# A change to a kernel

A Trainium2 kernel in Tile for eight cores. Each change is traced through the code before it is run; then its result is given, and at the end why.

## The inputs

From the reference program:

~~~python
kernel_name = 'mk_early_fusion_d1_tok_img1024_r4_cbb99f'
~~~

The reference program's inputs, by name, type and shape, before any split over the cores:

~~~text
x: bfloat16 [8, 3, 128, 128]
txt: bfloat16 [8, 128, 256]
L0_tok_ln1_g: bfloat16 [768]
L0_tok_ln1_b: bfloat16 [768]
L0_tok_W: bfloat16 [768, 256]
L0_tok_b: bfloat16 [256]
L0_tok_ln2_g: bfloat16 [256]
L0_tok_ln2_b: bfloat16 [256]
L0_attn_norm_g: bfloat16 [256]
L0_attn_norm_b: bfloat16 [256]
L0_attn_Wq: bfloat16 [256, 1024]
L0_attn_Wkv: bfloat16 [256, 2048]
L0_attn_q_scale: bfloat16 [64]
L0_attn_k_scale: bfloat16 [64]
L0_attn_null_kv: bfloat16 [16, 4, 64]
L0_attn_Wout: bfloat16 [1024, 256]
L0_ffn_W_up: bfloat16 [1024, 256]
L0_ffn_W_down: bfloat16 [256, 1024]
L0_ffn_W_q: bfloat16 [512, 256]
L0_ffn_keys: bfloat16 [4, 64, 2, 64]
L0_ffn_down_embed: bfloat16 [1024, 256]
L0_ffn_up_embed: bfloat16 [1024, 256]
~~~

## The kernel

This version passes the check below. Parts that the changes do not touch are left out, as marked.

~~~python
import math
import concourse.bass as bass
import concourse.tile as tile
from concourse import mybir
from concourse.replica_groups import get_cc_xor_peer_info
F32 = mybir.dt.float32
BF = mybir.dt.bfloat16
AF = mybir.ActivationFunctionType
OP = mybir.AluOpType
AX = mybir.AxisListType
PSUM = bass.MemoryType.PSUM
EPS = 1e-5
LN2 = math.log(2.0)
def input_shard_spec():
    s = ("core_a", "core_b", "hbm")
    return {"x": (s, None, None, None), "txt": (s, None, None)}
def kernel(tc, ins, outs):
    nc = tc.nc
    PE, V, A, G, SP = nc.tensor, nc.vector, nc.scalar, nc.gpsimd, nc.sync
    out = outs[0]
    with tc.tile_pool(name="cp", bufs=1) as cp:
        ps_cm = tc.tile_pool(name="ps", bufs=1, space=PSUM)
        pp = ps_cm.__enter__()
        def sb(shape, dt, name):
            return cp.tile(shape, dt, name=name)
        def s1(dt=F32):
            return pp.tile([128, 512 if dt == F32 else 1024], dt, name="s1", tag="s1", bufs=2)
        def d2(dt=F32):
            return pp.tile([128, 2, 512 if dt == F32 else 1024], dt, name="d2", tag="d2", bufs=3)
        def mm(o, l, r, start, stop, **kw):
            return PE.matmul(o, lhsT=l, rhs=r, start=start, stop=stop, **kw)
        A.preload_act_table_set("natural_log_exp_and_others")
        stage = sb([32, 128], BF, "stage")
        V.memset(stage[:], 0.0)
        V.memset(stage[0:1, 48:49], 1.0)
        V.memset(stage[0:1, 112:113], 1.0)
        stage2 = sb([32, 128], BF, "stage2")
        V.memset(stage2[:], 0.0)
        stage3 = sb([32, 128], BF, "stage3")
        V.memset(stage3[:], 0.0)
        xn = sb([128, 3, 128], BF, "xn")
        SP.dma_start(out=xn[:], in_=ins["x"][0].rearrange("c p w -> p c w"))
        txt = sb([128, 256], BF, "txtsb")
        A.dma_start(out=txt[:], in_=ins["txt"][0])
        A.dma_start(out=stage2[0:2, :], in_=ins["L0_attn_norm_g"].rearrange("(k p) -> k p", p=128))
        A.dma_start(out=stage2[2:4, :], in_=ins["L0_attn_norm_b"].rearrange("(k p) -> k p", p=128))
        wt = sb([128, 16, 256], BF, "wt")
        for hb in (0, 64):
            SP.dma_start(out=wt[hb : hb + 48], in_=ins["L0_tok_W"].rearrange("(f q) e -> q f e", q=48))
        wkv = sb([128, 2, 2048], BF, "wkv")
        wkv_ap = ins["L0_attn_Wkv"].rearrange("(k p) e -> p k e", p=128)
        SP.dma_start(out=wkv[:, :, 0:1024], in_=wkv_ap[:, :, 0:1024])
        for r0, n in ((0, "L0_tok_ln1_b"), (16, "L0_tok_ln1_g")):
            SP.dma_start(
                out=stage[r0 : r0 + 16, :].rearrange("p (a b) -> p a b", a=2)[:, :, 0:48],
                in_=ins[n].rearrange("(f q) -> f q", q=48).unsqueeze(1).to_broadcast([16, 2, 48]),
            )
        for hb in (0, 64):
            SP.dma_start(out=wt[hb + 48 : hb + 49, 0], in_=ins["L0_tok_b"][:].unsqueeze(0))
        wq = sb([128, 2, 1024], BF, "wq")
        SP.dma_start(out=wq[:], in_=ins["L0_attn_Wq"].rearrange("(k p) e -> p k e", p=128))
        g2b = sb([64, 2, 256], BF, "g2b")
        for i, n in enumerate(("L0_tok_ln2_g", "L0_tok_ln2_b")):
            SP.dma_start(out=g2b[:, i], in_=ins[n][:].partition_broadcast(64))
        qs_ap, ks_ap = ins["L0_attn_q_scale"][:], ins["L0_attn_k_scale"][:]
        nullk = sb([2, 1024], BF, "nullk")
        vimg = sb([66, 16, 65], BF, "vimg")
        null_ap = ins["L0_attn_null_kv"].rearrange("h (n i) d -> i n h d", i=2)
        SP.dma_start(out=nullk[:].rearrange("n (h d) -> n h d", h=16), in_=null_ap[0])
        SP.dma_start(out=stage3[0:1, :].rearrange("p (a b) -> p a b", a=2), in_=qs_ap.unsqueeze(0).unsqueeze(0).to_broadcast([1, 2, 64]))
        SP.dma_start(out=stage3[1:2, :].rearrange("p (a b) -> p a b", a=2), in_=ks_ap.unsqueeze(0).unsqueeze(0).to_broadcast([1, 2, 64]))
        keys = sb([128, 2, 128], BF, "keys")
        SP.dma_start(out=keys[:], in_=ins["L0_ffn_keys"].rearrange("h k p n -> (h k) (p n)").rearrange("(t q) c -> q t c", q=128))
        wqf = sb([128, 4, 256], BF, "wqf")
        SP.dma_start(out=wqf[:], in_=ins["L0_ffn_W_q"].rearrange("(a p) d -> p a d", p=128))
        SP.dma_start(out=wkv[:, :, 1024:2048], in_=wkv_ap[:, :, 1024:2048])
        SP.dma_start(out=vimg[64:66, :, 0:64], in_=null_ap[1])
        wout = sb([128, 8, 256], BF, "wout")
        SP.dma_start(out=wout[:], in_=ins["L0_attn_Wout"].rearrange("(k p) e -> p k e", p=128))
        ue = sb([128, 8, 256], BF, "ue")
        SP.dma_start(out=ue[:], in_=ins["L0_ffn_up_embed"].rearrange("(a p) d -> p a d", p=128))
        deT = sb([128, 2, 1024], BF, "deT")
        SP.dma_start_transpose(out=deT[:], in_=ins["L0_ffn_down_embed"][:, :])
        wupT = sb([128, 2, 1024], BF, "wupT")
        SP.dma_start_transpose(out=wupT[:], in_=ins["L0_ffn_W_up"][:, :])
        wdT = sb([128, 8, 256], BF, "wdT")
        SP.dma_start_transpose(out=wdT[:], in_=ins["L0_ffn_W_down"][:, :])
        def vset(*a):
            with tc.high_priority():
                V.memset(*a)
        evx = sb([128, 8, 256], BF, "evx")
        evi = sb([32, 8, 512], BF, "evi")
        b16 = sb([128, 128], F32, "b16")
        vset(b16[:], 1.0)
        b16v = b16[:].rearrange("p (a b) -> p a b", a=8)
        G.affine_select(out=b16v, in_=b16v, pattern=[[-16, 8], [0, 16]], compare_op=OP.is_ge, fill=0.0, base=0, channel_multiplier=1)
        G.affine_select(out=b16v, in_=b16v, pattern=[[16, 8], [0, 16]], compare_op=OP.is_ge, fill=0.0, base=15, channel_multiplier=-1)
        ident = sb([128, 128], BF, "ident")
        vset(ident[:], 1.0)
        G.affine_select(out=ident[:], in_=ident[:], pattern=[[-1, 128]], compare_op=OP.is_equal, fill=0.0, base=0, channel_multiplier=1)
        xr = sb([128, 8, 64], BF, "xr")
        vset(xr[:], 0.0)
        ind = sb([128, 160], BF, "ind")
        vset(ind[:], 0.0)
        vset(ind[0:64, 32:33], 1.0)
        vset(ind[64:128, 33:34], 1.0)
        rinvx = sb([128, 2, 130], BF, "rinvx")
        vset(rinvx[:], 0.0)
        rinvi = sb([128, 64], BF, "rinvi")
        vset(rinvi[:], 0.0)
        hcol = sb([16, 2], F32, "hcol")
        G.iota(hcol[:, 0:1], pattern=[[0, 1]], base=0, channel_multiplier=1, allow_small_or_imprecise_dtypes=True)
        lb = sb([16, 2], F32, "lb")
        V.tensor_scalar(out=lb[:, 0:1], in0=hcol[:, 0:1], scalar1=0.5 * LN2, scalar2=8 * LN2 + 3 * LN2 + 0.5 * LN2, op0=OP.mult, op1=OP.add)
        vset(lb[:, 1:2], 8 * LN2)
        indT = sb([128, 8, 2, 64], BF, "indT")
        G.memset(indT[:], 1.0)
        G.affine_select(out=indT[:], in_=indT[:], pattern=[[-2, 8], [-1, 2], [0, 64]], compare_op=OP.is_equal, fill=0.0, base=0, channel_multiplier=1)
        lbi = sb([32, 2], F32, "lbi")
        G.iota(lbi[:, 0:1], pattern=[[0, 1]], base=0, channel_multiplier=1, allow_small_or_imprecise_dtypes=True)
        V.tensor_scalar(out=lbi[:, 1:2], in0=lbi[:, 0:1], scalar1=0.5 * LN2, scalar2=3.5 * LN2, op0=OP.mult, op1=OP.add)
        vset(lbi[0:16, 1:2], 8 * LN2)
        dtx = sb([128, 194], BF, "dtx")
        dim = sb([128, 66], BF, "dim")
        for t in (dtx[:], dim[:]):
            G.iota(t[:, 0:64].rearrange("p (a b) -> p a b", a=2), pattern=[[1, 2], [2, 32]], base=2, channel_multiplier=0, allow_small_or_imprecise_dtypes=True)
            G.iota(t[:, 64:66], pattern=[[1, 2]], base=0, channel_multiplier=0, allow_small_or_imprecise_dtypes=True)
        G.iota(dtx[:, 66:194], pattern=[[1, 128]], base=66, channel_multiplier=0, allow_small_or_imprecise_dtypes=True)
        for blk in range(4):
            dv = dim[blk * 32 : blk * 32 + 32, 0:64].rearrange("p (a b) -> p a b", a=2)
            G.affine_select(out=dv, in_=dv, pattern=[[-1, 2], [-2, 32]], compare_op=OP.is_ge, fill=-1e30, base=blk % 2, channel_multiplier=2)
        sel = sb([128, 8, 194], BF, "sel")
        G.memset(sel[:], 1.0)
        for hb in (0, 64):
            G.affine_select(out=sel[hb : hb + 64], in_=sel[hb : hb + 64], pattern=[[-1, 8], [0, 194]], compare_op=OP.is_equal, fill=0.0, base=0, channel_multiplier=1)
        for r in (32, 96):
            G.tensor_copy(out=sel[r : r + 1], in_=dtx[r : r + 1].unsqueeze(1).to_broadcast([1, 8, 194]))
        mlt = sb([128, 3, 128], BF, "mlt")
        mrt = sb([128, 2, 64], BF, "mrt")
        G.memset(mlt[:], 1.0)
        vset(mrt[:], 0.0)
        for hb in (0, 64):
            G.affine_select(out=mlt[hb : hb + 64, 0:2], in_=mlt[hb : hb + 64, 0:2], pattern=[[64, 2], [-1, 128]], compare_op=OP.is_equal, fill=0.0, base=0, channel_multiplier=1)
            iv = mlt[hb : hb + 64, 2, 0:64].rearrange("p (a b) -> p a b", a=2)
            G.affine_select(out=iv, in_=iv, pattern=[[-1, 2], [-2, 32]], compare_op=OP.is_equal, fill=0.0, base=0, channel_multiplier=1)
            G.memset(mlt[hb : hb + 1, 0, 64:128], 1.0)
            G.memset(mlt[hb : hb + 1, 0, 0:1], 0.0)
            G.memset(mlt[hb : hb + 64, 2, 64:66], 0.0)
            G.affine_select(out=mrt[hb : hb + 64, 0], in_=mrt[hb : hb + 64, 0], pattern=[[1, 64]], compare_op=OP.is_ge, fill=-1e30, base=0, channel_multiplier=-1)
            iv = mrt[hb : hb + 64, 1].rearrange("p (a b) -> p a b", a=2)
            G.affine_select(out=iv, in_=iv, pattern=[[1, 2], [2, 32]], compare_op=OP.is_ge, fill=-1e30, base=0, channel_multiplier=-1)
        mrx = sb([128, 64], BF, "mrx")
        G.tensor_copy(out=mrx[:], in_=mrt[:, 0])
        for hb in (0, 64):
            G.memset(mrx[hb : hb + 1], -1e30)
        indTq = sb([128, 8, 2, 64], BF, "indTq")
        G.memset(indTq[:], 1.0)
        G.affine_select(out=indTq[:], in_=indTq[:], pattern=[[-2, 8], [-1, 2], [0, 64]], compare_op=OP.is_equal, fill=0.0, base=-16, channel_multiplier=1)
        dab = sb([128, 194], BF, "dab")
        G.tensor_copy(out=dab[:], in_=dtx[:])
        ql = sb([128, 2, 128], BF, "ql")
        vset(ql[:], 1.0)
        vset(ql[:, 1, 0:64], -1e28)
        for hb in (0, 64):
            dv = dab[hb : hb + 64, 66:194].rearrange("p (a b) -> p a b", a=2)
            G.affine_select(out=dv, in_=dv, pattern=[[0, 2], [-1, 64]], compare_op=OP.is_ge, fill=-1e30, base=0, channel_multiplier=1)
            for a in range(2):
                own, other = (ql[hb : hb + 64, a, k * 64 : k * 64 + 64] for k in (a, 1 - a))
                G.affine_select(out=own, in_=own, pattern=[[-1, 64]], compare_op=OP.is_equal, fill=0.0, base=0, channel_multiplier=1)
                G.affine_select(out=other, in_=other, pattern=[[0, 64]], compare_op=OP.is_equal, fill=0.0, base=-63, channel_multiplier=1)
        mpt = [sb([128, 128], BF, "mpt%d" % g) for g in range(4)]
        mpi = [sb([128, 128], BF, "mpi%d" % g) for g in range(4)]
        for g in range(4):
            vset(mpt[g][:], 0.0)
            vset(mpt[g][:, 32:33], 1.0)
            vset(mpt[g][:, 96:97], 1.0)
            vset(mpi[g][:], 0.0)
            vset(mpi[g][0:64, 32:33], 1.0)
            vset(mpi[g][64:128, 96:97], 1.0)
        hm = sb([128, 2], F32, "hm")
        vset(hm[:], 0.0)
        vset(hm[0:64, 0:1], 1.0)
        vset(hm[64:128, 1:2], 1.0)
        ident2 = sb([128, 64], BF, "ident2")
        G.tensor_copy(out=ident2[0:64], in_=ident[0:64, 0:64])
        G.tensor_copy(out=ident2[64:128], in_=ident[64:128, 64:128])
        xT = sb([128, 2, 194], BF, "xT")
        vset(xT[:, :, 64:66], 0.0)
        xnT = sb([128, 2, 192], BF, "xnT")
        def ln_stats(h, n, P, key, two=False):
            st = sb([P, 6], F32, "st" + key)
            V.bn_stats(out=st[:], in_=h)
            mv = sb([P, 2], F32, "mv" + key)
            V.bn_aggr(out=mv[:], in_=st[:])
            vv = sb([P, 2], F32, "vv" + key)
            k = 2 if two else 1
            V.tensor_scalar(out=vv[:, 0:1], in0=mv[:, 1:2], scalar1=1.0, scalar2=EPS, op0=OP.mult, op1=OP.add)
            if two:
                V.tensor_scalar(out=vv[:, 1:2], in0=mv[:, 1:2], scalar1=1.0 + EPS, scalar2=EPS * EPS, op0=OP.mult, op1=OP.add)
            lv = sb([P, 2], F32, "lv" + key)
            A.activation(out=lv[:, 0:k], in_=vv[:, 0:k], func=AF.Ln)
            r = sb([P, 2], F32, "r" + key)
            A.activation(out=r[:, 0:k], in_=lv[:, 0:k], func=AF.Exp, scale=-0.5)
            return mv, r
        def ln_apply(o, h, mv, r):
            V.tensor_scalar(out=o, in0=h, scalar1=mv[:, 0:1], scalar2=r, op0=OP.subtract, op1=OP.mult)
        vec = sb([128, 64], F32, "vec")
        gb = sb([128, 32], BF, "gb")
        qraw = sb([128, 8, 192], BF, "qraw")
        kraw = sb([128, 8, 194], BF, "kraw")
        sq = sb([128, 8, 192], BF, "sq")
        sk = sb([128, 8, 194], BF, "sk")
        qhat = sb([128, 8, 192], BF, "qhat")
        khat = sb([128, 8, 194], BF, "khat")
        vtxt = sb([128, 16, 65], BF, "vtxt")
        vset(vimg[:, :, 64:65], 1.0)
        vset(vtxt[:, :, 64:65], 1.0)
        kT = sb([128, 4, 64], BF, "kT")
        kbd = sb([128, 4, 128], BF, "kbd")
        kc = sb([128, 4, 16, 64], BF, "kc")
        wqT = sb([128, 2, 512], BF, "wqT")
        def bn(h, P, key):
            st = sb([P, 6], F32, "st" + key)
            V.bn_stats(out=st[:], in_=h)
            mv = sb([P, 2], F32, "mv" + key)
            V.bn_aggr(out=mv[:], in_=st[:])
            return mv
        def bn_var(mv, P, key, two):
            vv = sb([P, 2], F32, "vv" + key)
            V.tensor_scalar(out=vv[:, 0:1], in0=mv[:, 1:2], scalar1=1.0, scalar2=EPS, op0=OP.mult, op1=OP.add)
            if two:
                V.tensor_scalar(out=vv[:, 1:2], in0=mv[:, 1:2], scalar1=1.0 + EPS, scalar2=EPS * EPS, op0=OP.mult, op1=OP.add)
            return vv
        def bn_rs(vv, P, key, k):
            lv = sb([P, 2], F32, "lv" + key)
            A.activation(out=lv[:, 0:k], in_=vv[:, 0:k], func=AF.Ln)
            r = sb([P, 2], F32, "r" + key)
            A.activation(out=r[:, 0:k], in_=lv[:, 0:k], func=AF.Exp, scale=-0.5)
            return r
        def norm_apply(h, mv, r, P, key):
            res = []
            for i in range(2):
                o = sb([P, 256], BF, "xx%s%d" % (key, i))
                ln_apply(o[:], h, mv, r[:, i : i + 1])
                res.append(o)
            return res
        def norm_tpose(srcs, P):
            t = s1(BF)
            for i, src in enumerate(srcs):
                for k in range(2):
                    j = 2 * i + k
                    PE.transpose(t[:, j * 128 : j * 128 + P], src[:, k * 128 : k * 128 + 128], ident[0:P, 0:P])
            return t
        def norm_evac(t, P, col, ncol):
            A.copy(out=xT[:, :, col : col + P], in_=t[:, 0:256].rearrange("p (k c) -> p k c", k=2)[:, :, 0:P])
            for k in range(2):
                i = t[:, 256 + k * 128 : 256 + k * 128 + P]
                g, b = vec[:, 32 + k : 33 + k], vec[:, 34 + k : 35 + k]
                if P == 64 and k == 0:
                    V.tensor_scalar(out=xnT[:, k, ncol : ncol + P], in0=i, scalar1=g, scalar2=b, op0=OP.mult, op1=OP.add)
                else:
                    A.activation(out=xnT[:, k, ncol : ncol + P], in_=i, func=AF.Identity, scale=g, bias=b)
        def proj(o, w, src, c, cs):
            for k in range(2):
                mm(o, w[:, k, c * 128 : c * 128 + 128], src[:, k, cs], k == 0, k == 1)
        def rowsums(o, s, cs, r=0, first=True, last=True):
            for c in range(8):
                mm(o, ind[:, 32 - r - 2 * c : 160 - r - 2 * c], s[:, c, cs], first and c == 0, last and c == 7)
        def rsq(o, ssp, n, key):
            ssb = sb([16, 192], F32, "ssb" + key)
            V.tensor_scalar(out=ssb[:, 0:n], in0=ssp[0:16, 0:n], scalar1=1e-24, scalar2=65536.0, op0=OP.max, op1=OP.mult)
            A.activation(out=ssb[:, 0:n], in_=ssb[:, 0:n], func=AF.Ln)
            for dst, lo, hi, qi in o:
                A.activation(out=dst, in_=ssb[:, lo:hi], func=AF.Exp, scale=-0.5, bias=lb[:, qi : qi + 1])
        def spread(o, rinv, c, sel=None):
            mm(o, (sel or indT)[:, c].rearrange("p a b -> p (a b)"), rinv, True, True)
        def hats(hat, raw, t, qi):
            V.scalar_tensor_tensor(out=hat, in0=t, scalar=vec[:, qi : qi + 1], in1=raw, op0=OP.mult, op1=OP.mult)
        def vproj(stream, half, t):
            P, c0, dst = (128, 66, vtxt) if stream == "x" else (64, 0, vimg)
            for k in range(2):
                mm(t[0:P, :], xT[:, k, c0 : c0 + P], wkv[:, k, 1024 + half * 512 : 1536 + half * 512], k == 0, k == 1)
            return lambda: A.copy(out=dst[0:P, half * 8 : half * 8 + 8, 0:64], in_=t[0:P, :].rearrange("p (h d) -> p h d", h=8))
        def u_query():
            return (
                (lambda j: wqf[:, j % 4, (j // 4) * 128 : (j // 4) * 128 + 128]),
                (lambda q: wqT[:, q].rearrange("q (h p n) -> q p h n", h=4, p=2)))
        def wpair(*units, later=False):
            t = d2(BF)
            def unit(i, j0=0, j1=8):
                for j in range(j0, j1):
                    PE.transpose(t[:, i, j * 128 : j * 128 + 128], units[i][0](j), ident[:])
            if not later:
                for i in range(len(units)):
                    unit(i)
            def evac(copy, *n):
                for k in n:
                    o = units[k // 2][1](k % 2)
                    i = t[:, k // 2, (k % 2) * 512 : (k % 2) * 512 + 512]
                    if len(o.shape) == 4:
                        i = i.rearrange("q (p h n) -> q p h n", h=4, p=2)
                    copy(out=o, in_=i)
            evac.unit = unit
            return evac
        ENG = mybir.EngineType
        front = tc.manual_schedule(engines={ENG.PE, ENG.DVE, ENG.Activation, ENG.Pool})
        prio = tc.high_priority()
        prio.__enter__()
        front.__enter__()
        sst = sb([128, 2, 8], F32, "sst")
        xsq = sb([128, 3, 128], F32, "xsq")
        wu = d2()
        def warm(n):
            for i in range(n):
                mm(wu[:, 0, 0:256], ident[:], txt[:], True, True)
        warm(3)
        A.activation(out=xsq[:], in_=xn[:], func=AF.Square)
        V.tensor_reduce(out=sst[:, 0], in_=xn[:].rearrange("p c (w q) -> p w c q", q=16), axis=AX.XY, op=OP.add)
        V.tensor_reduce(out=sst[:, 1], in_=xsq[:].rearrange("p c (w q) -> p w c q", q=16), axis=AX.XY, op=OP.add)
        stp = wu[:, 1]
        mm(stp[:, 0:16], b16[:], sst[:].rearrange("p a b -> p (a b)"), True, True)
        m2 = sb([128, 2, 8], F32, "m2")
        V.tensor_scalar_mul(m2[:].rearrange("p a b -> p (a b)"), stp[:, 0:16], 1.0 / 768)
        var = sb([128, 8], F32, "var")
        V.tensor_tensor(out=var[:], in0=m2[:, 0], in1=m2[:, 0], op=OP.mult)
        V.scalar_tensor_tensor(out=var[:], in0=m2[:, 1], scalar=EPS, in1=var[:], op0=OP.add, op1=OP.subtract)
        V.tensor_scalar_max(var[:], var[:], EPS)
        rs1 = sb([128, 8], F32, "rs1")
        A.activation(out=rs1[:], in_=var[:], func=AF.Ln)
        A.activation(out=rs1[:], in_=rs1[:], func=AF.Exp, scale=-0.5)
        mvx = bn(txt[:], 128, "x")
        vvx = bn_var(mvx, 128, "x", True)
        nmr = sb([128, 8], F32, "nmr")
        V.scalar_tensor_tensor(out=nmr[:], in0=m2[:, 0], scalar=-1.0, in1=rs1[:], op0=OP.mult, op1=OP.mult)
        for w in range(8):
            o = xr[:, w, 0:48].rearrange("p (q c) -> p c q", c=3)
            i = xn[:, :, w * 16 : w * 16 + 16]
            if w % 4 == 3:
                A.activation(out=o, in_=i, func=AF.Identity, scale=rs1[:, w : w + 1], bias=nmr[:, w : w + 1])
            else:
                V.tensor_scalar(out=o, in0=i, scalar1=rs1[:, w : w + 1], scalar2=nmr[:, w : w + 1], op0=OP.mult, op1=OP.add)
            if w == 3:
                rx = bn_rs(vvx, 128, "x", 2)
        warm(13)
        sm = s1(BF)
        PE.transpose(sm[:, 0:32], stage2[:], ident[0:32, 0:32])
        PE.transpose(sm[:, 32:64], stage[:], ident[0:32, 0:32])
        V.tensor_copy(out=vec[:, 32:64], in_=sm[:, 0:32])
        V.tensor_copy(out=gb[:], in_=sm[:, 32:64])
        tp = s1(BF)
        for w in range(4):
            PE.transpose(tp[:, w * 128 : w * 128 + 128], xr[:, 2 * w : 2 * w + 2].rearrange("p a b -> p (a b)"), ident[:])
        xx = norm_apply(txt[:], mvx, rx, 128, "x")
        xg = sb([128, 8, 4, 16], BF, "xg")
        for w in range(4):
            V.tensor_tensor(
                out=xg[:, :, w],
                in0=tp[:, w * 128 : w * 128 + 128].rearrange("p (h f) -> p h f", h=8),
                in1=gb[:, 16:32].unsqueeze(1).to_broadcast([128, 8, 16]), op=OP.mult,
            )
        xgv = xg[:].rearrange("p h w f -> p (h w) f")
        V.tensor_tensor(out=xgv, in0=xgv, in1=gb[:, 0:16].unsqueeze(1).to_broadcast([128, 32, 16]), op=OP.add)
        norm_evac(norm_tpose(xx, 128), 128, 66, 64)
        warm(4)
        kx = d2()
        for c in range(8):
            proj(kx[:, c // 4, (c % 4) * 128 : (c % 4) * 128 + 128], wkv, xT, c, slice(66, 194))
        for b in range(2):
            A.copy(out=kraw[:, b * 4 : b * 4 + 4, 66:194], in_=kx[:, b].rearrange("p (c n) -> p c n", c=4))
            kr = kraw[:, b * 4 : b * 4 + 4, 66:194]
            V.tensor_tensor(out=sk[:, b * 4 : b * 4 + 4, 66:194], in0=kr, in1=kr, op=OP.mult)
        yp = wu[:, 1]
        for f in range(16):
            for par in range(2):
                K = 49 if f == 0 else 48
                mm(yp[par * 32 : par * 32 + 32, 0:256], xgv[par * 64 : par * 64 + K, :, f], wt[par * 64 : par * 64 + K, f], f == 0, f == 15)
        def qcopy(b):
            A.copy(out=qraw[:, b * 4 : b * 4 + 4, 64:192], in_=qx[:, b].rearrange("p (c n) -> p c n", c=4))
        def qsquare(b):
            qr = qraw[:, b * 4 : b * 4 + 4, 64:192]
            V.tensor_tensor(out=sq[:, b * 4 : b * 4 + 4, 64:192], in0=qr, in1=qr, op=OP.mult)
        def khx(b, o):
            hats(khat[:, b * 4 : b * 4 + 4, 66:194], kraw[:, b * 4 : b * 4 + 4, 66:194], o.rearrange("p (c n) -> p c n", c=4), 1)
        def qhx(b, o):
            hats(qhat[:, b * 4 : b * 4 + 4, 64:192], qraw[:, b * 4 : b * 4 + 4, 64:192], o.rearrange("p (c n) -> p c n", c=4), 0)
        nk = s1()
        for c in range(8):
            mm(nk[:, c * 2 : c * 2 + 2], nullk[:, c * 128 : c * 128 + 128], ident[0:2, 0:2], True, True)
        A.copy(out=kraw[:, :, 64:66], in_=nk[:, 0:16].rearrange("p (c n) -> p c n", c=8))
        km = s1(BF)
        PE.transpose(km[:, 256:288], stage3[:], ident[0:32, 0:32])
        for i in range(2):
            PE.transpose(km[:, i * 128 : i * 128 + 128], keys[:, i], ident[:])
        A.copy(out=kT[:].rearrange("p h k -> p (h k)"), in_=km[:, 0:256])
        y = yp[0:64, 0:256]
        mvt = bn(y, 64, "t2")
        vvt = bn_var(mvt, 64, "t2", False)
        rt = bn_rs(vvt, 64, "t2", 1)
        himg = sb([64, 256], F32, "himg")
        V.scalar_tensor_tensor(out=himg[:], in0=y, scalar=mvt[:, 0:1], in1=g2b[:, 0], op0=OP.subtract, op1=OP.mult)
        V.tensor_tensor(out=sk[:, :, 64:66], in0=kraw[:, :, 64:66], in1=kraw[:, :, 64:66], op=OP.mult)
        V.tensor_copy(out=vec[:, 0:32], in_=km[:, 256:288])
        eq = wpair(u_query())
        eq(A.copy, 0, 1)
        qx = d2()
        for c in range(8):
            proj(qx[:, c // 4, (c % 4) * 128 : (c % 4) * 128 + 128], wq, xnT, c, slice(64, 192))
        ssk = s1()
        rowsums(ssk[:, 0:130], sk, slice(64, 194))
        V.scalar_tensor_tensor(out=himg[:], in0=himg[:], scalar=rt[:, 0:1], in1=g2b[:, 1], op0=OP.mult, op1=OP.add)
        mvi = bn(himg[:], 64, "ai")
        vvi = bn_var(mvi, 64, "ai", True)
        ri = bn_rs(vvi, 64, "ai", 2)
        qcopy(0)
        rsq([(rinvx[0:16, 1, 0:130], 0, 130, 1)], ssk, 130, "kx")
        vxt = d2()
        vx = [vproj("x", i, vxt[:, i]) for i in range(2)]
        xi = [sb([64, 256], BF, "xi%d" % i) for i in range(2)]
        ti = []
        for i in range(2):
            ti.append(s1(BF))
            ln_apply(xi[i][:], himg[:], mvi, ri[:, i : i + 1])
            for k in range(2):
                PE.transpose(ti[i][:, k * 128 : k * 128 + 64], xi[i][:, k * 128 : k * 128 + 128], ident[0:64, 0:64])
        A.copy(out=xT[:, :, 0:64], in_=ti[0][:, 0:256].rearrange("p (k c) -> p k c", k=2)[:, :, 0:64])
        qcopy(1)
        qsquare(0)
        for k in range(2):
            V.tensor_scalar(out=xnT[:, k, 0:64], in0=ti[1][:, k * 128 : k * 128 + 64], scalar1=vec[:, 32 + k : 33 + k], scalar2=vec[:, 34 + k : 35 + k], op0=OP.mult, op1=OP.add)
        vx[0]()
        vx[1]()
        hkq = d2()
        def spread4(o, rinv, b, n, sel=None):
            for c in range(4):
                spread(o[:, c * n : c * n + n], rinv, b * 4 + c, sel)
        spread4(hkq[:, 0], rinvx[:, 1, 2:130], 0, 128)
# ... lines 437 to 443 left out
        ki, qi_ = (kqi[:, i].rearrange("p (c n) -> p c n", c=8) for i in range(2))
        A.activation(out=sk[:, :, 0:64], in_=ki, func=AF.Square)
        A.activation(out=sq[:, :, 0:64], in_=qi_, func=AF.Square)
        qsquare(1)
        khx(0, hkq[:, 0])
# ... lines 449 to 454 left out
        A.copy(out=kraw[:, :, 0:64], in_=ki)
# ... lines 456 to 459 left out
        V.tensor_scalar(out=ssbi[:], in0=ssi[0:32, 0:64], scalar1=1e-24, scalar2=65536.0, op0=OP.max, op1=OP.mult)
        A.activation(out=ssbi[:], in_=ssbi[:], func=AF.Ln)
        A.activation(out=rinvi[0:32], in_=ssbi[:], func=AF.Exp, scale=-0.5, bias=lbi[:, 1:2])
        nh = s1()
        for c in range(8):
# ... lines 465 to 468 left out
        A.copy(out=qraw[:, :, 0:64], in_=qi_)
# ... lines 470 to 472 left out
        def image_hat(b, o, qi):
            hat, raw = ((qhat, qraw), (khat, kraw))[qi]
            cs = slice(b * 4, b * 4 + 4)
            hats(hat[:, cs, 0:64], raw[:, cs, 0:64], o[:, (1 - qi) * 256 : (1 - qi) * 256 + 256].rearrange("p (c n) -> p c n", c=4), qi)
# ... lines 477 to 498 left out
        def att_max(g):
            t = d2()
            first = g == 0
            def image():
                for c2 in range(2):
                    for b in range(2):
                        rr = slice(b * 64, b * 64 + 64)
                        mm(t[rr, c2, 388:454], ident2[rr], dim[rr], not first, False, **kw)
                for c2 in range(2):
                    for b in range(2):
                        c = g * 2 + c2
                        rr = slice(b * 64, b * 64 + 64)
                        mm(t[rr, c2, 388:454], qhat[rr, c, 0:64], khat[rr, c, 0:66], False, True, **kw)
            if not first:
                image()
            tv = [t[:, b, 0:388].rearrange("p (c n) -> p c n", c=2) for b in range(2)]
# ... lines 515 to 518 left out
            for c2 in range(2):
                for b in range(2):
                    c = g * 2 + c2
                    rr = slice(b * 64, b * 64 + 64)
                    mm(t[:, b, c2 * 194 : c2 * 194 + 194], qhat[rr, c, 64:192], khat[rr, c, :], False, not first, **kw)
            if first:
                image()
            return t
        def att_red(g, t):
            mi = cp.tile([128, 2], F32, name="mi", bufs=2)
            V.tensor_reduce(out=mi[:], in_=t[:, :, 388:454], axis=AX.X, op=OP.max, negate=True)
            V.tensor_reduce(
                out=mpt[g][:].rearrange("p (b c) -> p b c", b=2)[:, :, g * 2 : g * 2 + 2],
                in_=t[:, :, 0:388].rearrange("p b (c n) -> p b c n", c=2), axis=AX.X, op=OP.max, negate=True)
            V.tensor_tensor(
                out=mpi[g][:].rearrange("p (b c) -> p b c", b=2)[:, :, g * 2 : g * 2 + 2],
                in0=mi[:].unsqueeze(1).to_broadcast([128, 2, 2]), in1=hm[:].unsqueeze(2).to_broadcast([128, 2, 2]), op=OP.mult)
        def att_mt(g, n=0):
            t = s1()
            for i in range(n):
                mm(t[:, 192:448], ident[:], txt[:], True, True)
            mm(t[:, 0:64], mpi[g][:], ident2[:], True, False, **kw)
            mm(t[:, 64:192], mpt[g][:], ident[:], False, True, **kw)
            mT = cp.tile([128, 192], BF, name="mT", bufs=2)
            V.tensor_copy(out=mT[:], in_=t[:, 0:192])
            mTs[g] = mT
        def att_exp(g):
            mT = mTs[g]
            for c2 in range(2):
# ... lines 548 to 558 left out
                for b in range(2):
                    h = 2 * c + b
                    sl = 2.0 ** (-(h + 1) / 2)
                    A.activation(out=pim[:, h], in_=t[0:66, b, 0:192], func=AF.Exp, scale=sl)
                    A.activation(out=ptx[:, h], in_=t[:, b, 192:320], func=AF.Exp, scale=sl)
        os_ = [sb([128, 6, 64], BF, "os%d" % i) for i in range(2)]
        def att_av(g):
            o = s1()
            for hh in range(4):
                h = g * 4 + hh
                sl = slice(hh * 65, hh * 65 + 65)
                mm(o[:, sl], pim[:, h, 64:192], vimg[:, h], True, False, **kw)
                mm(o[:, sl], ptx[:, h], vtxt[:, h], False, True, **kw)
            for hh in range(4):
                h = g * 4 + hh
                mm(o[hh // 2 * 64 : hh // 2 * 64 + 64, 260 + hh % 2 * 65 : 325 + hh % 2 * 65], pim[:, h, 0:64], vimg[:, h], True, True, **kw)
            return o
        def att_fin(g, o, parts=((0, 6),)):
            ov = o[:, 0:390].rearrange("p (h d) -> p h d", h=6)
            rz = cp.tile([128, 6], F32, name="rz", bufs=2)
            V.reciprocal(out=rz[:], in_=ov[:, :, 64])
            for a, b in parts:
                V.tensor_tensor(out=os_[g % 2][:, a:b], in0=ov[:, a:b, 0:64], in1=rz[:, a:b].unsqueeze(2).to_broadcast([128, b - a, 64]), op=OP.mult)
        def att_tt(g, copy, wide=False, i0=0, i1=3):
            tt = d2(BF)[:, 0] if wide else s1(BF)
            for i in range(i0, i1):
                h0 = (4, 0, 2)[i]
                PE.transpose(tt[:, i * 128 : i * 128 + 128], os_[g % 2][:, h0 : h0 + 2].rearrange("p h d -> p (h d)"), ident[:])
            copy(out=oT[:, g, i0 * 128 : i1 * 128], in_=tt[:, i0 * 128 : i1 * 128])
        def att_out(g, i):
            for j in range(2):
                c0 = (128 + j * 128, j * 64)[i]
                mm(hp[i], oT[:, g, c0 : c0 + 128], wout[:, g * 2 + j], g + j == 0, g + j == 4)
# ... lines 592 to 613 left out
        att_tt(0, A.copy, wide=True)
# ... lines 615 to 625 left out
        att_tt(3, V.tensor_copy, wide=True, i0=1)
# ... lines 627 to 629 left out
        att_tt(3, A.copy, i1=1)
# ... lines 631 to 639 left out
        x2T = sb([128, 2, 256], BF, "x2T")
        V.tensor_tensor(out=h2x[:], in0=hp[0], in1=txt[:], op=OP.add)
        stfx = sb([128, 6], F32, "stfx")
        V.bn_stats(out=stfx[:], in_=h2x[:])
        mvfx = sb([128, 2], F32, "mvfx")
        V.bn_aggr(out=mvfx[:], in_=stfx[:])
        vvfx = bn_var(mvfx, 128, "fx", False)
        rfx = bn_rs(vvfx, 128, "fx", 1)
        V.tensor_tensor(out=h2i[:], in0=hp[1][0:64], in1=himg[:], op=OP.add)
        ln_apply(x2x[:], h2x[:], mvfx, rfx[:, 0:1])
        stfi = sb([64, 6], F32, "stfi")
        V.bn_stats(out=stfi[:], in_=h2i[:])
# ... lines 652 to 654 left out
        V.tensor_copy(out=x2T[:, :, 128:256], in_=t[:, 0:256].rearrange("p (k c) -> p k c", k=2))
        mvfi = sb([64, 2], F32, "mvfi")
        V.bn_aggr(out=mvfi[:], in_=stfi[:])
        vvfi = bn_var(mvfi, 64, "fi", False)
        rfi = bn_rs(vvfi, 64, "fi", 1)
        ln_apply(x2i[:], h2i[:], mvfi, rfi[:, 0:1])
        qT = sb([128, 4, 192], BF, "qT")
# ... lines 662 to 665 left out
        A.copy(out=qT[:, :, 64:192], in_=tq[:].rearrange("p (c n) -> p c n", c=4))
        dx = sb([128, 1024], BF, "dx")
        di = sb([128, 1024], BF, "di")
        def dproj(c0, t, b):
            for k in range(2):
                mm(t[:, b, :], x2T[:, k, c0 : c0 + 128], deT[:, k, b * 512 : b * 512 + 512], k == 0, k == 1)
        def devac(dst, t, b):
            A.copy(out=dst[:, b * 512 : b * 512 + 512], in_=t[:, b])
# ... lines 674 to 690 left out
        A.copy(out=qT[:, :, 0:64], in_=tqi[:, 0:256].rearrange("p (c n) -> p c n", c=4))
# ... lines 692 to 699 left out
        def topk_tiles(nh, key):
            return [sb([128, nh] + d, F32, n + key) for d, n in (([16], "x16"), ([16], "ys"), ([2, 28], "cand"))] + [sb([128, nh], F32, n + key) for n in ("nmx", "thr")]
        def topk_max(T, sim, h):
            x16, ys = T[0:2]
            V.max(out=x16[:, h, 0:8], in_=sim[:, h * 128 : h * 128 + 16])
            V.max(out=x16[:, h, 8:16], in_=sim[:, h * 128 + 16 : h * 128 + 64])
            V.max(out=ys[:, h, 0:8], in_=sim[:, h * 128 + 64 : h * 128 + 128])
        def topk_cand(T, nh):
            x16, ys, cand = T[0:3]
            xg2 = x16[:].rearrange("p h (g i) -> p h g i", g=2)
            for o, i0, i1, nj in ((0, 0, 2, 8), (16, 2, 8, 2)):
                n = i1 - i0
                V.tensor_tensor(
                    out=cand[:, :, :, o : o + n * nj].rearrange("p h g (i j) -> p h g i j", i=n),
                    in0=xg2[:, :, :, i0:i1].unsqueeze(4).to_broadcast([128, nh, 2, n, nj]),
                    in1=ys[:, :, 0:nj].unsqueeze(2).unsqueeze(2).to_broadcast([128, nh, 2, n, nj]), op=OP.add)
        def topk_best(T, nh):
            for h in range(nh):
                V.max(out=T[1][:, h, 8:16], in_=T[2][:, h].rearrange("p a b -> p (a b)"))
        def topk_nmx(T):
            V.tensor_scalar_mul(T[3][:], T[1][:, :, 8], -1.0)
        def topk_size(T):
            V.tensor_reduce(out=T[4][:], in_=T[1][:], axis=AX.X, op=OP.max, apply_absolute_value=True)
        def topk_thr(T):
            V.scalar_tensor_tensor(out=T[4][:], in0=T[4][:], scalar=-4e-6, in1=T[1][:, :, 15], op0=OP.mult, op1=OP.add)
        def rest_arg(top, nh, key, eng):
            cand, s8, nmx = top[2], top[1][:, :, 8:16], top[3]
            arg = sb([128, nh, 36], F32, "arg" + key)
            nb = nmx[:].unsqueeze(2)
            eng.tensor_tensor(out=arg[:, :, 0:8], in0=s8, in1=nb.to_broadcast([128, nh, 8]), op=OP.add)
            eng.tensor_tensor(out=arg[:, :, 8:36], in0=cand[:, :, 1], in1=nb.to_broadcast([128, nh, 28]), op=OP.add)
            return arg
        def rest_exp(arg, nh, key):
            ex = sb([128, nh, 36], F32, "ex" + key)
            A.activation(out=ex[:], in_=arg[:], func=AF.Exp)
            return ex
        def zsum(ex, nh, key):
            z = sb([128, nh], F32, "z" + key)
            V.tensor_reduce(out=z[:], in_=ex[:, :, 0:8], axis=AX.X, op=OP.add)
            return z
        def recip(z, nh, key):
            rz = sb([128, nh], F32, "rzf" + key)
            V.reciprocal(out=rz[:], in_=z[:])
            return rz
        def chosen(top, nh, key):
            cand, s8 = top[2], top[1][:, :, 8:16]
            hi = sb([128, nh, 28], F32, "hi" + key)
            V.tensor_tensor(out=hi[:], in0=cand[:, :, 1], in1=s8[:, :, 7:8].to_broadcast([128, nh, 28]), op=OP.is_ge)
            return hi
        def rest(hi, ex, rz, d, nh, key):
            rd = sb([128, nh], F32, "rd" + key)
            V.tensor_tensor(out=rd[:], in0=rz[:], in1=d[:, 1023:1024].to_broadcast([128, nh]), op=OP.mult)
            G.tensor_tensor(out=hi[:], in0=hi[:], in1=ex[:, :, 8:36], op=OP.mult)
            G.tensor_tensor(out=hi[:], in0=hi[:], in1=rd[:].unsqueeze(2).to_broadcast([128, nh, 28]), op=OP.mult)
        def scores(key, s):
            t = d2()
            for b in range(2):
                if key == "x":
                    mm(t[:, b, :], qT[:, s, 64:192], kc[:, s].rearrange("p x y -> p (x y)")[:, b * 512 : b * 512 + 512], True, True)
                else:
                    for hh in range(2):
                        h = 2 * s + hh
                        mm(t[hh * 64 : hh * 64 + 64, b, :], qT[:, h, 0:64], kc[:, h].rearrange("p x y -> p (x y)")[:, b * 512 : b * 512 + 512], True, True)
            return t
        es, ws = {}, {}
        def expo(t, top, key, s):
            e = sb([128, 1024], BF, "e%s%d" % (key, s))
            A.activation(out=e[:].rearrange("p (b n) -> p b n", b=2), in_=t[:], func=AF.Exp, bias=top[3][:, s : s + 1])
            es[key, s] = e
        def pick(t, top, d, key, s, b0=0, b1=2):
            if (key, s) not in ws:
                ws[key, s] = sb([128, 1024], BF, "w%s%d" % (key, s))
            V.scalar_tensor_tensor(
                out=ws[key, s][:].rearrange("p (b n) -> p b n", b=2)[:, b0:b1], in0=t[:, b0:b1], scalar=top[4][:, s : s + 1],
                in1=d[:].rearrange("p (b n) -> p b n", b=2)[:, b0:b1], op0=OP.is_ge, op1=OP.mult)
        def mult(key, s, eng, c0=0, c1=1024):
            w = ws[key, s][:, c0:c1]
            eng.tensor_tensor(out=w, in0=w, in1=es[key, s][:, c0:c1], op=OP.mult)
        def silu(**k):
            return A.activation(func=AF.Silu, **k)
        act = sb([128, 8, 192], BF, "act")
        def upproj(q):
            t = s1()
            for j in range(2):
                a = q * 2 + j
                for k in range(2):
                    mm(t[:, j * 192 : j * 192 + 192], wupT[:, k, a * 128 : a * 128 + 128], x2T[:, k, 64:256], k == 0, k == 1)
            return t
        def upact(q, t):
            silu(out=act[:, q * 2 : q * 2 + 2], in_=t[:, 0:384].rearrange("p (c n) -> p c n", c=2))
        def dense(f, cs, P, a0, a1):
            for a in range(a0, a1):
                mm(f[0:P, 0:256], act[:, a, cs], wdT[:, a], a == 0, False, skip_group_check=True)
        def hisum(key, hi):
            v = sb([128, 1], F32, "vsum" + key)
            silu(out=hi[:], in_=hi[:], accum_out=v[:])
            G.tensor_copy(out=vm[key][:, 127:128], in_=v[:])
        def wsilu(key, s, rz, c0=0, c1=1024):
            w = ws[key, s][:, c0:c1]
            silu(out=w, in_=w, scale=rz[:, s : s + 1])
        def outer(key, s, fx16, fy):
            e = sb([128, 1024], BF, "e%s%d" % (key, s))
            G.tensor_tensor(
                out=e[:].rearrange("p (x y) -> p x y", x=16), in0=fx16.unsqueeze(2).to_broadcast([128, 16, 64]),
                in1=fy.unsqueeze(1).to_broadcast([128, 16, 64]), op=OP.mult)
            es[key, s] = e
# ... lines 806 to 815 left out
        for h in (2, 3):
            A.activation(out=e3f[:, h - 2, 0:16], in_=simx[:, h * 128 : h * 128 + 16], func=AF.Exp, bias=nm3[:, h - 2, 0:1])
            A.activation(out=e3f[:, h - 2, 16:80], in_=simx[:, h * 128 + 64 : h * 128 + 128], func=AF.Exp, bias=nm3[:, h - 2, 1:2])
        for b in range(2):
            devac(di, tdi, b)
# ... lines 821 to 832 left out
        V.tensor_tensor(out=nmi[:, :, 0], in0=topi[0][:, :, 0], in1=topi[0][:, :, 8], op=OP.max)
# ... lines 834 to 846 left out
        for h in range(2):
            A.activation(out=eif[:, h, 0:16], in_=simi[:, h * 128 : h * 128 + 16], func=AF.Exp, bias=nmi[:, h, 0:1])
            A.activation(out=eif[:, h, 16:80], in_=simi[:, h * 128 + 64 : h * 128 + 128], func=AF.Exp, bias=nmi[:, h, 1:2])
        expo(sx1, topx, "x", 1)
        exx = rest_exp(argx, 4, "x")
# ... lines 852 to 881 left out
        def wtransx(s, first=False):
            for a in range(8):
                mm(wpx[:, a // 4, (a % 4) * 128 : (a % 4) * 128 + 128], ws["x", s][:, a * 128 : a * 128 + 128], ident[:], first and a % 4 == 0, s == 3 and a < 7, skip_group_check=True)
# ... lines 885 to 902 left out
        def wtransi(s, half):
            for a in range(half * 4, half * 4 + 4):
                mm(wpi[half][:, 0, (a % 4) * 64 : (a % 4) * 64 + 64], ws["i", s][:, a * 128 : a * 128 + 128], ident2[:], s == 0 and a % 4 == 0, s == 1, skip_group_check=True)
            if s == 0 and half == 1:
                mm(wpi[1][:, 0, 192:256], vm["i"][:], ident2[:], False, False, skip_group_check=True)
# ... lines 908 to 911 left out
        def evac_x(b, copy):
            copy(out=wTx[:, b * 4 : b * 4 + 4].rearrange("p c n -> p (c n)"), in_=wpx[:, b])
        def evac_i(b, copy):
            copy(out=wTi[:, b * 4 : b * 4 + 4].rearrange("p c n -> p (c n)"), in_=wpi[b][:, 0, 0:256])
        def experts(f, w, P, half, j0=0, j1=4):
            for a in range(half * 4 + j0, half * 4 + j1):
                mm(f[0:P, 0:256], w[:, a], ue[:, a], False, a == 7, skip_group_check=True)
# ... lines 919 to 934 left out
        wsilu("i", 1, rzi, 512, 1024)
        V.tensor_tensor(out=minex[:], in0=fx[:, 0:256], in1=h2x[:], op=OP.add)
        evac_i(0, V.tensor_copy)
        wtransi(1, 1)
        experts(fi, wTi, 64, 0)
        evac_i(1, A.copy)
        experts(fi, wTi, 64, 1)
        V.tensor_tensor(out=minei[:], in0=fi[0:64, 0:256], in1=h2i[:], op=OP.add)
        front.__exit__(None, None, None)
        prio.__exit__(None, None, None)
        ps_cm.__exit__(None, None, None)
        def lanes(mask):
            return bin(mask).count("1")
        with tc.collective(replica_groups=[list(range(8))], shared_outs=[evx[:], evi[:]], sems=2) as cc:
            sx, si = cc.sems
# ... lines 950 to 965 left out
        A.dma_start(out=out[0, 64:192, :], in_=minex[:])
# ... lines 967 to 972 left out
~~~

## The check

Each version is built for the chip and then run in the instruction-level simulator with its race detector on. The run must end, and the outputs must be finite and agree with the reference within bounds. A version can fail by a data race, a semaphore race, a deadlock, NaN or inf, wrong values, a read of memory that it has not written, or a refusal by the build. The simulator fills memory that was never written with NaN and refuses most reads of bytes that still belong to an earlier tile. Tile gives a tile its slot at its first write; tiles of one tag take their slots in the order in which the code first writes them, while other ready work may be reordered; a deadlock over slots is found when the kernel is built.

## Change 1, to the kernel above

~~~diff
--- before.py
+++ after.py
@@ -227,11 +227,16 @@
             return mv
         def bn_var(mv, P, key, two):
             vv = sb([P, 2], F32, "vv" + key)
+            if not two:
+                nc.gpsimd.tensor_scalar(out=vv[:, 0:1], in0=mv[:, 1:2], scalar1=EPS, scalar2=-0.5, op0=OP.add, op1=OP.pow)
+                return vv
             V.tensor_scalar(out=vv[:, 0:1], in0=mv[:, 1:2], scalar1=1.0, scalar2=EPS, op0=OP.mult, op1=OP.add)
             if two:
                 V.tensor_scalar(out=vv[:, 1:2], in0=mv[:, 1:2], scalar1=1.0 + EPS, scalar2=EPS * EPS, op0=OP.mult, op1=OP.add)
             return vv
         def bn_rs(vv, P, key, k):
+            if k == 1:
+                return vv
             lv = sb([P, 2], F32, "lv" + key)
             A.activation(out=lv[:, 0:k], in_=vv[:, 0:k], func=AF.Ln)
             r = sb([P, 2], F32, "r" + key)
~~~

### Trace

1. The hunks.
 - `bn_var`, new branch for `not two`: one Pool `tensor_scalar` writes `vv[:, 0:1]` from `mv[:, 1:2]`, add EPS then pow -0.5, and returns. The tile "vv"+key is [P, 2] F32 in SBUF pool `cp`.
 - `bn_rs`, new branch for `k == 1`: returns its argument; the tiles "lv"+key and "r"+key are no longer made, and two ScalarE activations go. No PSUM bank, no explicit semaphore and no pool tag in PSUM is touched.

2. Callers. With `two` False: `vvt = bn_var(mvt, 64, "t2", False)`, `vvfx = bn_var(mvfx, 128, "fx", False)`, `vvfi = bn_var(mvfi, 64, "fi", False)`. With k = 1: `rt = bn_rs(vvt, 64, "t2", 1)`, `rfx = bn_rs(vvfx, 128, "fx", 1)`, `rfi = bn_rs(vvfi, 64, "fi", 1)`. Could one side of a pair take the new branch and the other not? The keys "x" and "ai" pass True and 2, and keep both old halves. The three pairs match one to one among the printed lines. `ln_stats` has its own inline code and is not altered.

3. Arithmetic. Before: vv = var*1 + EPS, then Ln, then Exp with scale -0.5, that is (var+EPS)^-0.5. After: op0 add gives var+EPS, op1 pow gives the same power. For var = 0.25 both give about 1.99996. Could the base be negative? bn_aggr yields a variance, and EPS = 1e-5 is added, so the base is positive. The immediate order (scalar1 with op0, scalar2 with op1) is the one used by the old line `scalar1=1.0, scalar2=EPS, op0=OP.mult, op1=OP.add`. The result stays F32, and the former spline error of Exp and Ln goes away.

4. Unwritten bytes. Only column 0 of `vv` is written. Which columns are read? `scalar=rt[:, 0:1]` in the himg line, `rfx[:, 0:1]` and `rfi[:, 0:1]` in `ln_apply`. Each is column 0 over P partitions, as written. Column 1 was already unwritten in this case, and no printed line reads it. `norm_apply`, which reads columns 0 and 1, is called with `rx` alone.

5. Operand legality. Is any operand in PSUM, which Pool cannot reach? `mv` and `vv` come from `sb`, so SBUF. For "t2" the statistics are taken from `y = yp[0:64, 0:256]`, PSUM, but by `V.bn_stats`; Pool sees only `mvt`. Both operands start at partition 0, at offsets of 4-byte multiples. `OP.pow` as an ALU op on Pool is not described by the Trainium skill; the printed kernel has no other pow, so a residual build risk stays. Nothing printed forbids it.

6. Ordering DVE to Pool to DVE. For "t2": `V.bn_aggr(out=mv[:], ...)` writes, Pool reads, then `V.scalar_tensor_tensor(out=himg[:], in0=himg[:], scalar=rt[:, 0:1], ...)` reads. All are tracked tile accesses, and Tile emits the semaphores for read-after-write across engines. The same holds for `mvfx` before `ln_apply(x2x...)` and `mvfi` before `ln_apply(x2i...)`. The Pool neighbours, such as the mask builders, write other tiles.

7. Deadlock. `front` fixes the order of PE, DVE, Activation and Pool. Can Pool be held by something that needs its own later result? At "t2" Pool waits for bn_aggr, which needs `yp`, made by matmuls earlier in code order. Those need `ident`, `b16` and others from Pool instructions written before `front`. At "fx" and "fi" the sources are `hp` and `himg`, also earlier. Every edge points backwards in code order, so no cycle appears. The setup Pool instructions precede `front` in the code and need only memsets and earlier Pool results.

8. Removed waits. The Ln and Exp pairs leave ScalarE three times. Did another access lean on their order? The next ScalarE work after "t2" includes `eq(A.copy, 0, 1)`, which waits on its own transposes, tracked per tile. The PSUM tile `wu` was read by DVE in `bn_stats` and the himg line, never by those activations. No slot release depended on them either: "lv" and "r" were distinct names with bufs=1. SBUF use shrinks slightly. The ranges partly left out (`att_exp`, `att_max`, 652 to 654) hold lines that cannot be checked here.

9. Engine sharing. Pool and DVE contend for the shared SBUF port pair; the Trainium skill's SBUF page describes this as an exclusive lock in which the loser blocks, so it costs time and not correctness. DVE's two-input himg line has both inputs at partition 0, so the cross-quadrant case does not arise.

10. Weighing. The riskiest new access is the Pool pow with its write of `vv[:, 0:1]`; it is closed for data by the column-0 readers and Tile's tracked dependency, and is open only on builder support of pow on Pool. No printed line leads to a failure. The forecast is a pass, with a build refusal as the main remaining risk.

Verdict before the run: it passes the check (chance of passing: 84 in 100).

### Result

The version was refused by the build.

~~~text
AssertionError: tensor_scalar on nc.gpsimd: op0=add and op1=pow must each be one of bypass, add, subtract, mult, max, min, is_equal, is_gt, is_ge, is_le, is_lt, the Pool engine's TENSOR_SCALAR op set (neuron-cc: NCC_IXCG966 "Instruction engine check failed (Pool)"; a bit-vector op pair is a Vector-engine-only form there, NCC_IBIR766). not_equal and the bit-vector ops run on nc.vector.tensor_scalar; divide, pow, mod and abs_max on neither engine's tensor_scalar
~~~

## Why change 1 failed

Another version passed the same check. Against the failing version:

~~~diff
--- before.py
+++ after.py
@@ -225,20 +225,16 @@
             mv = sb([P, 2], F32, "mv" + key)
             V.bn_aggr(out=mv[:], in_=st[:])
             return mv
+        epst = sb([128, 2], F32, "epst")
+        vset(epst[:, 0:1], EPS)
+        vset(epst[:, 1:2], EPS * EPS)
         def bn_var(mv, P, key, two):
-            vv = sb([P, 2], F32, "vv" + key)
-            if not two:
-                nc.gpsimd.tensor_scalar(out=vv[:, 0:1], in0=mv[:, 1:2], scalar1=EPS, scalar2=-0.5, op0=OP.add, op1=OP.pow)
-                return vv
-            V.tensor_scalar(out=vv[:, 0:1], in0=mv[:, 1:2], scalar1=1.0, scalar2=EPS, op0=OP.mult, op1=OP.add)
+            lv = sb([P, 2], F32, "lv" + key)
+            A.activation(out=lv[:, 0:1], in_=mv[:, 1:2], func=AF.Ln, bias=epst[0:P, 0:1])
             if two:
-                V.tensor_scalar(out=vv[:, 1:2], in0=mv[:, 1:2], scalar1=1.0 + EPS, scalar2=EPS * EPS, op0=OP.mult, op1=OP.add)
-            return vv
-        def bn_rs(vv, P, key, k):
-            if k == 1:
-                return vv
-            lv = sb([P, 2], F32, "lv" + key)
-            A.activation(out=lv[:, 0:k], in_=vv[:, 0:k], func=AF.Ln)
+                A.activation(out=lv[:, 1:2], in_=mv[:, 1:2], func=AF.Ln, scale=1.0 + EPS, bias=epst[0:P, 1:2])
+            return lv
+        def bn_rs(lv, P, key, k):
             r = sb([P, 2], F32, "r" + key)
             A.activation(out=r[:, 0:k], in_=lv[:, 0:k], func=AF.Exp, scale=-0.5)
             return r
~~~

The message objects to one instruction, the Pool `tensor_scalar` that the change put into `bn_var`: `nc.gpsimd.tensor_scalar(out=vv[:, 0:1], in0=mv[:, 1:2], scalar1=EPS, scalar2=-0.5, op0=OP.add, op1=OP.pow)`. The rule comes from the message: each of op0 and op1 must be in the Pool engine's TENSOR_SCALAR set, which is bypass, add, subtract, mult, max, min and five comparisons (is_equal, is_gt, is_ge, is_le, is_lt). `add` is in it and `pow` is not. The message adds that divide, pow, mod and abs_max belong to neither engine's `tensor_scalar`, so moving the same op pair to `V` would not help.

The line is built at the first call with `two` False, likely `bn_var(mvt, 64, "t2", False)`; the message does not name the call. Operands, shapes and ordering play no part.

The repair deletes that line and the early `return vv`, and takes the inverse square root through ScalarE again: `func=AF.Ln, bias=epst[0:P, 0:1]` in `bn_var`, then `func=AF.Exp, scale=-0.5` in `bn_rs`. With EPS in the bias, Ln sees var + EPS, and half the negative logarithm under Exp gives (var + EPS)^-0.5. No `pow` is left, so the fault is cured and not merely silenced.

On a chip. The build refuses this version, so no program exists and nothing reaches a chip.

The trace in hindsight. Step 5 went wrong. It reached the deciding place, noting that "`OP.pow` as an ALU op on Pool is not described by the Trainium skill; the printed kernel has no other pow", and then closed with "Nothing printed forbids it". That treats a missing rule as permission. The printed code gave reason for doubt: its Pool arithmetic uses `OP.mult` in `rest` and `outer`, and every inverse square root goes through `AF.Ln` and `AF.Exp` with `scale=-0.5`, although a single `pow` would have been shorter. The op list itself is printed nowhere before the message, so doubt was the most those lines supported; the forecast needed far less confidence than 84.

Step 7 has a small slip: it says the matmuls of `yp` need `b16`, but they read `xgv` and `wt`; `b16` feeds the statistics in `stp`, from which `xgv` descends. The pairing of callers in step 2 and the column-0 reads in step 4 hold.

To carry over. When a change gives an engine's `tensor_scalar` an ALU op that the kernel uses nowhere else, check that op against the engine's own `tensor_scalar` op set before tracing data and order: `pow` is in neither the Pool nor the Vector engine's `tensor_scalar` set.
